# Graph layers: directed convolutions and multi-head attention over 256-node graphs

A Trainium2 kernel in raw Bass, and a series of changes to it. Each change is traced through the code, then its result is given.

Each layer function allocates its SBUF and PSUM tensors and its semaphores, and then gives every engine its own instruction stream. `for_graphs` emits graph 0, a `Fori` loop that handles two graphs per turn, and the last graph, so buffers indexed by `parity` alternate between graphs. The sync engine issues the DMAs, TensorE does transposes and matmuls into PSUM, ScalarE does activations and the high halves of the split operands, VectorE does reductions, low halves and normalisation statistics, and GpSimd does powers, masks and elementwise adds. Counting semaphores order work across the engines: an instruction adds to a count with `then_inc`, and a consumer waits for a value computed from the graph number and, where needed, the head or tile. `release` clears a layer's semaphores and places a barrier before the next layer.

## The inputs

The reference program's inputs, by name, type and shape:

~~~text
x: float32 [32, 256, 384]
adj: float32 [32, 256, 256]
L0_gnn_W_left: float32 [384, 384]
L0_gnn_b_left: float32 [384]
L0_gnn_W_self: float32 [384, 384]
L0_gnn_b_self: float32 [384]
L0_gnn_W_right: float32 [384, 384]
L0_gnn_b_right: float32 [384]
L0_gnn_gamma: float32 [384]
L0_gnn_beta: float32 [384]
L1_gnn_Wq: float32 [384, 384]
L1_gnn_bq: float32 [384]
L1_gnn_Wk: float32 [384, 384]
L1_gnn_bk: float32 [384]
L1_gnn_Wv: float32 [384, 384]
L1_gnn_bv: float32 [384]
L1_gnn_beta: float32 []
L2_gnn_Wq: float32 [384, 384]
L2_gnn_Wk: float32 [384, 384]
L2_gnn_Wv: float32 [384, 384]
L2_gnn_bv: float32 [384]
L2_gnn_Wo: float32 [384, 384]
L2_gnn_bo: float32 [384]
L3_gnn_Wl: float32 [2, 384, 384]
L3_gnn_bl: float32 [2, 384]
L3_gnn_Ws: float32 [2, 384, 384]
L3_gnn_bs: float32 [2, 384]
L3_gnn_Wr: float32 [2, 384, 384]
L3_gnn_br: float32 [2, 384]
L3_gnn_ln_w: float32 [2, 384]
L3_gnn_ln_b: float32 [2, 384]
~~~

## The kernel

This version passes the check below. Parts that the changes do not touch are left out, as marked.

~~~python
from contextlib import ExitStack
import concourse.bass as bass
from concourse import mybir
F32 = mybir.dt.float32
F32R = mybir.dt.float32r
ACT = mybir.ActivationFunctionType
ALU = mybir.AluOpType
AX = mybir.AxisListType.X
P = 128
NODES = 256
D = 384
HEADS = 12
HD = D // HEADS
RT = NODES // P
CT = D // P
PER_TILE = P // HD
LN_EPS_PRE = 1e-5
LN_EPS_GNN = 1e-12
MASKED = -9.0e15
LARGE = 3.0e38
def wait(eng, sem, value):
    if isinstance(value, int) and value <= 0:
        return
    eng.wait_ge(sem, value)
def rows(dram, b):
    return dram[bass.ds(b, 1)].rearrange("a (t p) n -> p (a t) n", p=P)
def chunks(dram):
    return dram.rearrange("(c p) n -> p c n", p=P)
def spread(vector):
    return vector.partition_broadcast(P)
def for_graphs(eng, graphs, body):
    assert graphs % 2 == 0 and graphs >= 4
    body(0, 0, True, False)
    with eng.Fori(0, graphs // 2 - 1) as turn:
        body(turn * 2 + 1, 1, False, False)
        body(turn * 2 + 2, 0, False, False)
    body(graphs - 1, 1, False, True)
def release(nc, sems):
    nc.clear_and_free_semaphores(sems)
    nc.all_engine_barrier()
def split_terms(hi, lo):
    return ((hi[0], hi[1]), (hi[0], lo[1]), (lo[0], hi[1]))
def make_constants(nc, pool, ident, upper, lower, made):
# ... lines 44 to 52 left out
    pool.affine_select(out=upper[:], in_=upper[:], compare_op=ALU.is_gt, fill=0.0, base=0,
                       pattern=[[0, RT], [-1, P]], channel_multiplier=1).then_inc(made, 1)
    pool.affine_select(out=lower[:], in_=lower[:], compare_op=ALU.is_gt, fill=0.0, base=0,
                       pattern=[[0, RT], [1, P]], channel_multiplier=-1).then_inc(made, 1)
    return 6
def digcn_layer(nc, tag, graphs, src, adj, weights, biases, gamma, beta, residual, dst, norm):
    scale = float(D) ** -0.5
    with ExitStack() as ctx:
        def sb(name, shape, dt=F32):
            return ctx.enter_context(nc.sbuf_tensor(f"{tag}_{name}", shape, dt))
        def ps(name, shape):
            return ctx.enter_context(nc.psum_tensor(f"{tag}_{name}", shape, F32))
        sems = []
        ctx.callback(lambda: release(nc, sems))
        def sem(name):
            sems.append(nc.alloc_semaphore(f"{tag}_{name}"))
            return sems[-1]
        ident = sb("ident", [P, P])
        upper = sb("upper", [P, RT, P])
        lower = sb("lower", [P, RT, P])
        w_raw = sb("w_raw", [P, 3, CT, D])
        w_hi = sb("w_hi", [P, 3, CT, D], F32R)
        w_lo = sb("w_lo", [P, 3, CT, D], F32R)
        bias = sb("bias", [P, 3, D])
        gamma_sb = sb("gamma", [P, D])
        beta_sb = sb("beta", [P, D])
        x_sb = sb("x", [P, RT, D])
        h_sb = sb("h", [P, RT, D])
        ht_hi = sb("ht_hi", [P, CT, NODES], F32R)
# ... lines 82 to 89 left out
        proj = sb("proj", [P, 3, RT, D])
        ctx_sb = sb("ctx", [P, RT, D])
        normed = sb("normed", [P, RT, D])
        scaled = sb("scaled", [P, RT, D])
        res_sb = sb("res", [P, RT, D])
        out_sb = sb("out", [P, RT, D])
        pre_stats = sb("pre_stats", [P, RT, 6])
        pre_mv = sb("pre_mv", [P, RT, 2])
        pre_var = sb("pre_var", [P, RT])
        pre_rstd = sb("pre_rstd", [P, RT])
        pre_shift = sb("pre_shift", [P, RT])
        minus_half = sb("minus_half", [P, RT])
        gate = sb("gate", [P, 2])
        neg_max = sb("neg_max", [P, RT])
        row_max = sb("row_max", [P, RT])
        exp_sum = sb("exp_sum", [P, RT])
        delta_sum = sb("delta_sum", [P, RT])
        diag = sb("diag", [P, RT])
        denom = sb("denom", [P, RT])
        inv = sb("inv", [P, RT])
        post_stats = sb("post_stats", [P, RT, 6])
        post_mv = sb("post_mv", [P, RT, 2])
        post_sq = sb("post_sq", [P, RT])
        post_full = sb("post_full", [P, RT])
        post_var = sb("post_var", [P, RT])
# ... lines 115 to 160 left out
        def _(sp):
            def load_front(b):
                if norm:
                    wait(sp, h_ready, 2 * b)
                    sp.dma_start(x_sb[:], rows(src, b)).then_inc(x_loaded, 16)
                else:
                    wait(sp, ht_ready, 2 * b)
                    sp.dma_start(h_sb[:], rows(src, b)).then_inc(h_ready, 16)
            def load_adj(b):
                wait(sp, delta_made, 2 * b)
                sp.dma_start(adj_sb[:], rows(adj, b)).then_inc(adj_loaded, 16)
            def load_res(b):
                wait(sp, out_made, b)
                sp.dma_start(res_sb[:], rows(residual, b)).then_inc(res_loaded, 16)
            def store(b):
                sp.wait_ge(out_made, b + 1)
                sp.dma_start(rows(dst, b), out_sb[:]).then_inc(stored, 16)
            load_front(0)
            for m in range(3):
                sp.dma_start(w_raw[:, m], chunks(weights[m])).then_inc(w_loaded, 16)
            load_adj(0)
            for m in range(3):
                sp.dma_start(bias[:, m], spread(biases[m])).then_inc(vec_loaded, 16)
            sp.dma_start(gamma_sb[:], spread(gamma)).then_inc(vec_loaded, 16)
            sp.dma_start(beta_sb[:], spread(beta)).then_inc(vec_loaded, 16)
            load_front(1)
            if residual is not None:
# ... lines 188 to 203 left out
        def _(pool):
            made = make_constants(nc, pool, ident, upper, lower, consts_made)
            assert made == n_consts
            pool.memset(minus_half[:], -0.5).then_inc(half_made, 1)
            pool.wait_ge(half_made, 1)
            pool.wait_ge(vec_loaded, 16 * 5)
            def pre_power(b):
                if norm:
                    pool.wait_ge(pre_steps, 5 * b + 4)
                    pool.tensor_tensor(pre_rstd[:], pre_var[:], minus_half[:], ALU.pow).then_inc(pre_pow, 1)
            def post_power(b):
                pool.wait_ge(post_steps, 9 * b + 7)
                pool.tensor_tensor(post_pow[:], post_var[:], minus_half[:], ALU.pow).then_inc(post_pow_made, 1)
            def affine(b):
                g = gamma_sb[:].unsqueeze(1).to_broadcast([P, RT, D])
                a = beta_sb[:].unsqueeze(1).to_broadcast([P, RT, D])
                pool.wait_ge(normed_made, 2 * b + 2)
                pool.tensor_tensor(scaled[:], normed[:], g, ALU.mult).then_inc(gamma_done, 1)
                pool.wait_ge(gamma_done, b + 1)
                wait(pool, out_made, b)
                pool.tensor_tensor(scaled[:], scaled[:], a, ALU.add).then_inc(beta_done, 1)
            def graph(b, parity, first, last):
                if not first:
                    post_power(b - 1)
                if not last:
                    pre_power(b + 1)
                if not first:
                    affine(b - 1)
# ... lines 232 to 236 left out
        def _(act):
            for m in range(3):
                act.wait_ge(w_loaded, 48)
                nc.scalar.copy(w_hi[:, m], w_raw[:, m]).then_inc(w_hi_made, 1)
            def normalise(b):
                if norm:
                    act.wait_ge(pre_steps, 5 * b + 5)
                    wait(act, ht_ready, 2 * b)
                    for t in range(RT):
                        nc.scalar.activation(h_sb[:, t], x_sb[:, t], ACT.Relu, bias=pre_shift[:, t:t + 1],
                                             scale=pre_rstd[:, t:t + 1]).then_inc(h_ready, 1)
            def split_ht(b):
                for n, (c0, c1) in enumerate(((0, 2), (2, 3))):
                    act.wait_ge(ht_ready, 2 * b + n + 1)
                    nc.scalar.copy(ht_hi[:, c0:c1], ht_ps[n][:, 0:c1 - c0]).then_inc(ht_hi_made, 1)
            def exponentials(b):
                act.wait_ge(max_steps, 2 * b + 2)
                wait(act, inv_steps, 2 * b)
                for t in range(RT):
                    nc.scalar.activation(exp_sb[:, t], u_ps[:, t], ACT.Exp, bias=neg_max[:, t:t + 1], scale=scale,
                                         accum_out=exp_sum[:, t:t + 1]).then_inc(exp_made, 1)
            def post_normalise(b):
                act.wait_ge(post_steps, 9 * b + 9)
                wait(act, gamma_done, b)
                for t in range(RT):
                    nc.scalar.activation(normed[:, t], ctx_sb[:, t], ACT.Identity, bias=post_shift[:, t:t + 1],
                                         scale=post_scale[:, t:t + 1]).then_inc(normed_made, 1)
            def graph(b, parity, first, last):
                exponentials(b)
                if not last:
                    normalise(b + 1)
                if not first:
                    post_normalise(b - 1)
                if not last:
                    split_ht(b + 1)
# ... lines 272 to 276 left out
        def _(dve):
            for m in range(3):
                dve.wait_ge(w_hi_made, m + 1)
                nc.vector.tensor_tensor(w_lo[:, m], w_raw[:, m], w_hi[:, m].bitcast(F32),
                                        ALU.subtract).then_inc(w_split, 1)
            dve.wait_ge(vec_loaded, 16 * 5)
            dve.wait_ge(consts_made, n_consts)
            def pre_norm(b):
                if not norm:
                    return
                dve.wait_ge(x_loaded, 16 * b + 16)
                for t in range(RT):
                    last_stats = nc.vector.bn_stats(pre_stats[:, t], x_sb[:, t])
                last_stats.then_inc(pre_steps, 1)
                dve.wait_ge(pre_steps, 5 * b + 1)
                wait(dve, h_ready, 2 * b)
                nc.vector.memset(gate[:, 0:1], 0.0)
                for t in range(RT):
                    nc.vector.bn_aggr(pre_mv[:, t], pre_stats[:, t]).then_inc(pre_steps, 1)
                dve.wait_ge(pre_steps, 5 * b + 3)
                nc.vector.tensor_scalar(pre_var[:], pre_mv[:, :, 1], LN_EPS_PRE, None, ALU.add).then_inc(pre_steps, 1)
            def pre_norm_end(b):
                if not norm:
                    return
                dve.wait_ge(pre_pow, b + 1)
                nc.vector.scalar_tensor_tensor(out=pre_shift[:], in0=pre_mv[:, :, 0], scalar=-1.0, in1=pre_rstd[:],
                                               op0=ALU.mult, op1=ALU.mult).then_inc(pre_steps, 1)
            def split_ht(b):
                for n, (c0, c1) in enumerate(((0, 2), (2, 3))):
                    dve.wait_ge(ht_hi_made, 2 * b + n + 1)
                    nc.vector.tensor_tensor(ht_lo[:, c0:c1], ht_ps[n][:, 0:c1 - c0], ht_hi[:, c0:c1].bitcast(F32),
                                            ALU.subtract).then_inc(ht_split, 1)
            def maxima(b):
                dve.wait_ge(u_ready, b + 1)
                nc.vector.tensor_reduce(row_max[:], u_ps[:], AX, ALU.max).then_inc(max_steps, 1)
                dve.wait_ge(max_steps, 2 * b + 1)
                nc.vector.tensor_scalar(neg_max[:], row_max[:], -scale, None, ALU.mult).then_inc(max_steps, 1)
            def add_self(b):
                for t in range(RT):
                    dve.wait_ge(ctx_ready, 2 * b + t + 1)
                    nc.vector.scalar_tensor_tensor(out=ctx_sb[:, t], in0=proj[:, 1, t], scalar=diag[:, t:t + 1],
                                                   in1=ctx_ps[t][:, 0:D], op0=ALU.mult,
                                                   op1=ALU.add).then_inc(ctx_made, 1)
                dve.wait_ge(ctx_made, 2 * b + 2)
                for t in range(RT):
                    nc.vector.bn_stats(post_stats[:, t], ctx_sb[:, t]).then_inc(post_steps, 1)
                dve.wait_ge(post_steps, 9 * b + 2)
                nc.vector.memset(gate[:, 1:2], 0.0)
                for t in range(RT):
                    nc.vector.bn_aggr(post_mv[:, t], post_stats[:, t]).then_inc(post_steps, 1)
                dve.wait_ge(post_steps, 9 * b + 4)
                nc.vector.tensor_tensor(post_sq[:], post_mv[:, :, 1], inv[:], ALU.mult).then_inc(post_steps, 1)
                dve.wait_ge(post_steps, 9 * b + 5)
                nc.vector.tensor_tensor(post_full[:], post_sq[:], inv[:], ALU.mult).then_inc(post_steps, 1)
                dve.wait_ge(post_steps, 9 * b + 6)
                nc.vector.tensor_scalar(post_var[:], post_full[:], LN_EPS_GNN, None, ALU.add).then_inc(post_steps, 1)
            def add_self_end(b):
                dve.wait_ge(post_pow_made, b + 1)
                nc.vector.tensor_tensor(post_scale[:], post_pow[:], inv[:], ALU.mult).then_inc(post_steps, 1)
                dve.wait_ge(post_steps, 9 * b + 8)
                nc.vector.scalar_tensor_tensor(out=post_shift[:], in0=post_mv[:, :, 0], scalar=-1.0,
                                               in1=post_scale[:], op0=ALU.mult, op1=ALU.mult).then_inc(post_steps, 1)
            def weigh(b):
                dve.wait_ge(adj_loaded, 16 * b + 16)
                for t in range(RT):
                    dve.wait_ge(exp_made, 2 * b + t + 1)
# ... lines 343 to 345 left out
                for t in range(RT):
                    nc.vector.tensor_tensor_reduce(diag_junk[:, t], delta[:, t, t * P:(t + 1) * P], ident[:], 1.0, 0.0,
                                                   ALU.mult, ALU.add, diag[:, t:t + 1]).then_inc(diag_made, 1)
                nc.vector.scalar_tensor_tensor(out=denom[:], in0=exp_sum[:], scalar=1e-10, in1=delta_sum[:],
                                               op0=ALU.mult, op1=ALU.add).then_inc(inv_steps, 1)
                dve.wait_ge(inv_steps, 2 * b + 1)
                nc.vector.reciprocal(inv[:], denom[:]).then_inc(inv_steps, 1)
            def store_proj(b, n):
                m, t = n // RT, n % RT
                dve.wait_ge(proj_ready, 6 * b + n + 1)
                nc.vector.tensor_tensor(proj[:, m, t], proj_ps[n % 2][:, 0:D], bias[:, m],
                                        ALU.add).then_inc(proj_stored, 1)
            def store_dt(b):
                dve.wait_ge(dt_ready, b + 1)
                nc.vector.tensor_tensor(left_t[:], dt_ps[:, 0:2], upper[:], ALU.mult).then_inc(dt_stored, 1)
                nc.vector.tensor_tensor(right_t[:], dt_ps[:, 0:2], lower[:], ALU.mult).then_inc(dt_stored, 1)
                nc.vector.tensor_copy(off_t[:], dt_ps[:, 2:4]).then_inc(dt_stored, 1)
            def finish(b):
                dve.wait_ge(beta_done, b + 1)
                wait(dve, stored, 16 * b)
                if residual is None:
                    nc.vector.tensor_scalar(out_sb[:], scaled[:], 0.0, None, ALU.max).then_inc(out_made, 1)
                else:
                    dve.wait_ge(res_loaded, 16 * b + 16)
                    nc.vector.scalar_tensor_tensor(out=out_sb[:], in0=scaled[:], scalar=0.0, in1=res_sb[:],
                                                   op0=ALU.max, op1=ALU.add).then_inc(out_made, 1)
# ... lines 372 to 399 left out
        def _(pe):
            pe.wait_ge(consts_made, n_consts)
            def transpose_h(b):
                pe.wait_ge(h_ready, h_per * (b + 1))
                for c in range(CT):
                    for t in range(RT):
                        done = nc.tensor.transpose(ht_ps[c // 2][:, c % 2, t * P:(t + 1) * P],
                                                   h_sb[:, t, c * P:(c + 1) * P], ident[:])
                    if c > 0:
                        done.then_inc(ht_ready, 1)
# ... lines 410 to 430 left out
            def transpose_delta(b):
                pe.wait_ge(delta_made, 2 * b + 2)
                wait(pe, dt_stored, 3 * b)
                for n, (j, i) in enumerate(((0, 0), (1, 1), (1, 0), (0, 1))):
                    done = nc.tensor.transpose(dt_ps[:, n], delta[:, i, j * P:(j + 1) * P], ident[:])
                done.then_inc(dt_ready, 1)
# ... lines 437 to 446 left out
            transpose_h(0)
            pe.wait_ge(w_split, 3)
            def graph(b, parity, first, last):
                scores(b)
                project(b)
                transpose_delta(b)
                if not last:
                    transpose_h(b + 1)
                attend(b)
            for_graphs(pe, graphs, graph)
def mha_layer(nc, tag, graphs, src, adj, weights, qk_bias, v_bias, beta, w_out, out_bias, scale, dst):
    masked = beta is not None
    mats = 3 if w_out is None else 4
    groups = HEADS // PER_TILE
    with ExitStack() as ctx:
        def sb(name, shape, dt=F32):
            return ctx.enter_context(nc.sbuf_tensor(f"{tag}_{name}", shape, dt))
        def ps(name, shape):
            return ctx.enter_context(nc.psum_tensor(f"{tag}_{name}", shape, F32))
        sems = []
        ctx.callback(lambda: release(nc, sems))
        def sem(name):
            sems.append(nc.alloc_semaphore(f"{tag}_{name}"))
            return sems[-1]
        ident = sb("ident", [P, P])
        w_hi = sb("w_hi", [P, mats, CT, D], F32R)
        w_lo = sb("w_lo", [P, mats, CT, D], F32R)
        w_raw = sb("w_raw", [P, CT, D])
        qk_bias_sb = sb("qk_bias", [P, 2, CT])
        v_bias_sb = sb("v_bias", [P, D])
        beta_raw = sb("beta_raw", [P, 1])
        beta_sb = sb("beta", [P, 1])
        out_bias_sb = sb("out_bias", [P, D])
        x_sb = sb("x", [P, RT, D])
        h_sb = sb("h", [P, RT, D])
        ht_hi = sb("ht_hi", [P, CT, NODES], F32R)
# ... lines 483 to 494 left out
        exp_sum = [sb(f"exp_sum{n}", [P, HEADS, RT]) for n in range(2)]
        inv = sb("inv", [P, HEADS, RT])
        att_t = sb("att_t", [P, CT, NODES])
        att = sb("att", [P, RT, D])
        res_sb = sb("res", [P, RT, D])
        out_sb = sb("out", [P, RT, D])
        stats = sb("stats", [P, RT, 6])
        mv = sb("mv", [P, RT, 2])
        var = sb("var", [P, RT])
        rstd = sb("rstd", [P, RT])
        shift = sb("shift", [P, RT])
        minus_half = sb("minus_half", [P, RT])
        gate = sb("gate", [P, HEADS + 1])
        if not masked:
            fold = [sb(f"fold{n}", [P, PER_TILE * RT, NODES >> (n + 1)]) for n in range(7)]
            neg_sum = [sb(f"neg_sum{n}", [P, HEADS, RT, 1]) for n in range(2)]
            sum_counts = sb("sum_counts", [P, HEADS, RT])
            keep = sb("keep", [P, HEADS, RT])
            inv_sum = sb("inv_sum", [P, HEADS, RT])
            att_t_hi = sb("att_t_hi", [P, CT, NODES], F32R)
            att_t_lo = sb("att_t_lo", [P, CT, NODES], F32R)
            res_bias = sb("res_bias", [P, RT, D])
        s_ps = [ps(f"s_ps{n}", [P, RT, NODES]) for n in range(2)]
        t_ps = [ps(f"t_ps{n}", [P, RT, NODES]) for n in range(2)]
        o_ps = ps("o_ps", [P, 512])
# ... lines 520 to 572 left out
        def ahead(b, parity, s):
            return (b, parity, s) if s < HEADS else (b + 1, 1 - parity, s - HEADS)
        def feature(s):
            place, chunk = s // CT, s % CT
            return chunk * P + place * HD
        def ring(parity, s):
            return (parity + s // PER_TILE) % 2 * PER_TILE + s % PER_TILE
        @block.sync
        def _(sp):
            def load_x(b):
                wait(sp, h_ready, 2 * b)
                sp.dma_start(x_sb[:], rows(src, b)).then_inc(x_loaded, 16)
            def load_adj(b):
                wait(sp, sbias_made, b)
                sp.dma_start(adj_sb[:], rows(adj, b)).then_inc(adj_loaded, 16)
            def load_res(b):
                wait(sp, out_made if masked else res_bias_made, b)
                sp.dma_start(res_sb[:], rows(src, b)).then_inc(res_loaded, 16)
            def stack(b, parity):
                wait(sp, scores_ready, HEADS * (b - 1))
                sp.wait_ge(qk_split, 6 * b + 6)
                for place in range(PER_TILE):
                    rows_of = parts[HD * place:HD * (place + 1)]
                    for n, part, which in ((0, slice(0, 3, 2), slice(0, 2)),
                                           (1, slice(0, 1), slice(0, 1)),
                                           (1, slice(3, 4), slice(1, 2)),
                                           (2, slice(1, 2), slice(0, 1)),
                                           (2, slice(2, 3), slice(1, 2))):
                        sp.dma_start(stacks[parity][HD * n:HD * (n + 1), place, :, which].bitcast(F32),
                                     rows_of[:, :, part].bitcast(F32)).then_inc(stacked[place], 16)
            def store(b):
                sp.wait_ge(out_made, out_per * b + out_per)
                sp.dma_start(rows(dst, b), out_sb[:]).then_inc(stored, 16)
            load_x(0)
            for m in range(mats):
                wait(sp, w_split, m)
                sp.dma_start(w_raw[:], chunks(w_out if m == 3 else weights[m])).then_inc(w_loaded, 16)
                if m == 0:
                    load_adj(0)
                    sp.dma_start(v_bias_sb[:], spread(v_bias)).then_inc(vec_loaded, 16)
                    if masked:
                        for n in range(2):
                            sp.dma_start(qk_bias_sb[:, n], qk_bias[n]).then_inc(vec_loaded, 16)
                        sp.dma_start(beta_raw[:], spread(beta)).then_inc(vec_loaded, 16)
                    else:
                        sp.dma_start(out_bias_sb[:], spread(out_bias)).then_inc(vec_loaded, 16)
            load_x(1)
            load_adj(1)
# ... lines 621 to 634 left out
            for_graphs(sp, graphs, graph)
            store(graphs - 1)
            sp.wait_ge(stored, 16 * graphs)
        @block.gpsimd
        def _(pool):
            make_constants(nc, pool, ident, None, None, ident_made)
            pool.memset(minus_half[:], -0.5).then_inc(half_made, 1)
            pool.wait_ge(half_made, 1)
            def power(b):
                pool.wait_ge(stat_steps, 5 * b + 4)
                pool.tensor_tensor(rstd[:], var[:], minus_half[:], ALU.pow).then_inc(pow_made, 1)
            def make_sbias(b, parity):
                pool.wait_ge(adj_loaded, 16 * b + 16)
                wait(pool, sbias_made, b)
                pool.tensor_tensor(adj_beta[:], adj_sb[:], beta_sb[:].unsqueeze(2).to_broadcast([P, RT, NODES]),
                                   ALU.mult).then_inc(mask_steps, 1)
                pool.tensor_scalar(adj_mask[:], adj_sb[:], 0.0, MASKED / scale, ALU.is_le,
                                   ALU.mult).then_inc(mask_steps, 1)
                pool.wait_ge(mask_steps, 2 * b + 2)
                wait(pool, scores_read, 2 * HEADS * (b - 1))
                pool.tensor_tensor(sbias[parity][:], adj_mask[:], adj_beta[:], ALU.add).then_inc(sbias_made, 1)
            def fold_scores(b, parity, g):
                at = ring(parity, g * PER_TILE)
                pool.wait_ge(scores_read, 2 * HEADS * b + 2 * PER_TILE * (g + 1))
                wait(pool, keep_steps, 3 * (b - 1))
                values = neg_scores[:, at:at + PER_TILE].rearrange("p h t n -> p (h t) n")
                for n in range(folds):
                    width = NODES >> (n + 1)
                    wait(pool, fold_steps, folds * groups * b + folds * g + n)
                    to = (fold[n][:] if n < folds - 1 else neg_sum[parity][:, g * PER_TILE:(g + 1) * PER_TILE]
                          .rearrange("p h t n -> p (h t) n"))
                    pool.tensor_tensor(to, values[:, :, 0:width], values[:, :, width:2 * width],
                                       ALU.add).then_inc(fold_steps, 1)
                    values = to
            def add_out_bias(b):
                pool.wait_ge(res_loaded, 16 * b + 16)
                wait(pool, out_made, out_per * b)
                pool.tensor_tensor(res_bias[:], res_sb[:], out_bias_sb[:].unsqueeze(1).to_broadcast([P, RT, D]),
                                   ALU.add).then_inc(res_bias_made, 1)
            def add_res(b):
                pool.wait_ge(att_made, 2 * b + 2)
                pool.wait_ge(res_loaded, 16 * b + 16)
                wait(pool, stored, 16 * b)
                pool.tensor_tensor(out_sb[:], att[:], res_sb[:], ALU.add).then_inc(out_made, 1)
# ... lines 679 to 682 left out
            else:
                pool.wait_ge(vec_loaded, 16 * vectors)
            def graph(b, parity, first, last):
                if not last:
# ... lines 687 to 704 left out
        def _(act):
            for m in range(mats):
                act.wait_ge(w_loaded, 16 * (m + 1))
                nc.scalar.copy(w_hi[:, m], w_raw[:]).then_inc(w_hi_made, 1)
            act.wait_ge(vec_loaded, 16 * vectors)
            def normalise(b):
                act.wait_ge(stat_steps, 5 * b + 5)
                wait(act, ht_ready, 2 * b)
                for t in range(RT):
                    nc.scalar.activation(h_sb[:, t], x_sb[:, t], ACT.Relu, bias=shift[:, t:t + 1],
                                         scale=rstd[:, t:t + 1]).then_inc(h_ready, 1)
            def split_ht(b):
                for n, (c0, c1) in enumerate(((0, 2), (2, 3))):
                    act.wait_ge(ht_ready, 2 * b + n + 1)
                    nc.scalar.copy(ht_hi[:, c0:c1].rearrange("p c n -> p (c n)"),
                                   f_ps[n][:, 0:(c1 - c0) * NODES]).then_inc(ht_hi_made, 1)
# ... lines 721 to 732 left out
            def exponentials(b, parity, s):
                wait(act, pt_ready, HEADS * b + s - 3)
                if s == 0:
                    wait(act, inv_made, b - 1)
                for t in range(RT):
                    act.wait_ge(scores_read, 2 * HEADS * b + 2 * s + t + 1)
                    nc.scalar.activation(probs[:, s % 4, t], neg_scores[:, ring(parity, s), t], ACT.Exp,
                                         bias=neg_max[parity][:, s, t:t + 1], scale=-1.0,
                                         accum_out=exp_sum[parity][:, s, t:t + 1]).then_inc(exp_made, 1)
            def store_pt(b, parity, s):
                act.wait_ge(pt_ready, HEADS * b + s + 1)
                wait(act, mixed, groups * b + s // PER_TILE - 1)
                nc.scalar.copy(probs_t[:, ring(parity, s)], t_ps[s % 2][:]).then_inc(pt_stored_act, 1)
            def store_mix(b, g):
                act.wait_ge(mixed, groups * b + g + 1)
                wait(act, c_ready, 2 * b)
                nc.scalar.copy(att_t[:, g], o_ps[:, 0:NODES]).then_inc(mix_stored, 1)
            def split_att(b):
                wait(act, y_ready, 2 * b)
                for n, (c0, c1) in enumerate(((0, 2), (2, 3))):
                    act.wait_ge(at_ready, 2 * b + n + 1)
                    nc.scalar.copy(att_t_hi[:, c0:c1].rearrange("p c n -> p (c n)"),
                                   f_ps[n][:, 0:(c1 - c0) * NODES]).then_inc(at_hi_made, 1)
# ... lines 756 to 783 left out
        def _(dve):
            if masked:
                dve.wait_ge(vec_loaded, 16 * vectors)
                nc.vector.tensor_scalar(beta_sb[:], beta_raw[:], 1.0 / scale, None, ALU.mult).then_inc(beta_scaled, 1)
            for m in range(mats):
                dve.wait_ge(w_hi_made, m + 1)
                nc.vector.tensor_tensor(w_lo[:, m], w_raw[:], w_hi[:, m].bitcast(F32),
                                        ALU.subtract).then_inc(w_split, 1)
            dve.wait_ge(vec_loaded, 16 * vectors)
            def norm_start(b):
                dve.wait_ge(x_loaded, 16 * b + 16)
                for t in range(RT):
                    last_stats = nc.vector.bn_stats(stats[:, t], x_sb[:, t])
                last_stats.then_inc(stat_steps, 1)
                dve.wait_ge(stat_steps, 5 * b + 1)
                wait(dve, h_ready, 2 * b)
                nc.vector.memset(gate[:, HEADS:], 0.0)
                for t in range(RT):
                    nc.vector.bn_aggr(mv[:, t], stats[:, t]).then_inc(stat_steps, 1)
                dve.wait_ge(stat_steps, 5 * b + 3)
                nc.vector.tensor_scalar(var[:], mv[:, :, 1], LN_EPS_PRE, None, ALU.add).then_inc(stat_steps, 1)
            def norm_end(b):
                dve.wait_ge(pow_made, b + 1)
                nc.vector.scalar_tensor_tensor(out=shift[:], in0=mv[:, :, 0], scalar=-1.0, in1=rstd[:],
                                               op0=ALU.mult, op1=ALU.mult).then_inc(stat_steps, 1)
            def split_ht(b):
                for n, (c0, c1) in enumerate(((0, 2), (2, 3))):
                    dve.wait_ge(ht_hi_made, 2 * b + n + 1)
                    nc.vector.tensor_tensor(ht_lo[:, c0:c1].rearrange("p c n -> p (c n)"),
                                            f_ps[n][:, 0:(c1 - c0) * NODES],
                                            ht_hi[:, c0:c1].rearrange("p c n -> p (c n)").bitcast(F32),
                                            ALU.subtract).then_inc(ht_split, 1)
            def split_qk(b, t):
                for n in range(2):
                    dve.wait_ge(qk_hi_made, 6 * b + 2 * t + n + 1)
                    to, bank, high = parts[:, t, 2 * n + 1], f_ps[n][:, 0:NODES], parts[:, t, 2 * n].bitcast(F32)
                    if masked:
                        nc.vector.scalar_tensor_tensor(out=to, in0=bank, scalar=qk_bias_sb[:, n, t:t + 1], in1=high,
                                                       op0=ALU.add, op1=ALU.subtract).then_inc(qk_split, 1)
                    else:
                        nc.vector.tensor_tensor(to, bank, high, ALU.subtract).then_inc(qk_split, 1)
            def store_v(b, parity):
                wait(dve, mixed, groups * (b - 1))
                for t in range(RT):
                    dve.wait_ge(v_ready, 2 * b + t + 1)
                    nc.vector.tensor_tensor(v_sb[parity][:, t], f_ps[t][:, 0:D], v_bias_sb[:],
                                            ALU.add).then_inc(v_stored, 1)
            def make_sbias(b, parity):
                dve.wait_ge(adj_loaded, 16 * b + 16)
                nc.vector.tensor_scalar(sbias[parity][:], adj_sb[:], 1.0 / scale, None, ALU.mult).then_inc(sbias_made, 1)
            def read_scores(b, parity, s):
                if s == 0:
                    dve.wait_ge(sbias_made, b + 1)
                wait(dve, exp_made, 2 * (HEADS * b + s - 7))
                if not masked and s % PER_TILE == 0:
                    wait(dve, fold_steps, folds * (groups * b + s // PER_TILE - 1))
                dve.wait_ge(scores_ready, HEADS * b + s + 1)
                nc.vector.memset(gate[:, s:s + 1], 0.0)
                for t in range(RT):
                    nc.vector.tensor_tensor_reduce(neg_scores[:, ring(parity, s), t], s_ps[s % 2][:, t],
                                                   sbias[parity][:, t], -scale, LARGE, ALU.add, ALU.min,
                                                   neg_max[parity][:, s, t:t + 1]).then_inc(scores_read, 1)
            def store_pt(b, parity, s):
                dve.wait_ge(pt_ready, HEADS * b + s + 1)
                wait(dve, mixed, groups * b + s // PER_TILE - 1)
                nc.vector.tensor_copy(probs_t[:, ring(parity, s)], t_ps[s % 2][:]).then_inc(pt_stored_dve, 1)
            def invert_sums(b, parity):
                dve.wait_ge(exp_made, 2 * HEADS * (b + 1))
                if masked:
                    nc.vector.reciprocal(inv[:], exp_sum[parity][:]).then_inc(inv_made, 1)
# ... lines 854 to 861 left out
                dve.wait_ge(keep_steps, 3 * b + 3)
                nc.vector.tensor_tensor(inv[:], keep[:], inv_sum[:], ALU.mult).then_inc(inv_made, 1)
            def store_att(b, t):
                if t == 0:
# ... lines 866 to 871 left out
                nc.vector.tensor_tensor(
                    att[:, t].rearrange("p (c j d) -> p j c d", c=CT, d=HD),
                    c_ps[:, 0:D].rearrange("p (j c d) -> p j c d", j=PER_TILE, d=HD),
                    inv[:, :, t].rearrange("p (j c) -> p j c", c=CT).unsqueeze(3).to_broadcast([P, PER_TILE, CT, HD]),
                    ALU.mult).then_inc(att_made, 1)
            def split_att(b):
                for n, (c0, c1) in enumerate(((0, 2), (2, 3))):
                    dve.wait_ge(at_hi_made, 2 * b + n + 1)
                    nc.vector.tensor_tensor(att_t_lo[:, c0:c1].rearrange("p c n -> p (c n)"),
                                            f_ps[n][:, 0:(c1 - c0) * NODES],
                                            att_t_hi[:, c0:c1].rearrange("p c n -> p (c n)").bitcast(F32),
                                            ALU.subtract).then_inc(at_split, 1)
            def finish(b, t):
                if t == 0:
                    dve.wait_ge(res_bias_made, b + 1)
                    wait(dve, stored, 16 * b)
                dve.wait_ge(y_ready, 2 * b + t + 1)
                nc.vector.tensor_tensor(out_sb[:, t], c_ps[:, 0:D], res_bias[:, t], ALU.add).then_inc(out_made, 1)
# ... lines 890 to 928 left out
            for t in range(RT):
                store_att(graphs - 1, t)
            if not masked:
                split_att(graphs - 1)
                for t in range(RT):
                    finish(graphs - 1, t)
        @block.tensor
        def _(pe):
            pe.wait_ge(ident_made, 2)
            def transpose_h(b):
                pe.wait_ge(h_ready, 2 * b + 2)
                if not masked:
                    wait(pe, at_split, 2 * (b - 2))
                for c in range(CT):
                    for t in range(RT):
                        done = nc.tensor.transpose(f_ps[c // 2][:, (c % 2 * RT + t) * P:(c % 2 * RT + t + 1) * P],
                                                   h_sb[:, t, c * P:(c + 1) * P], ident[:])
                    if c > 0:
                        done.then_inc(ht_ready, 1)
            def project_qk(b, c_out):
                if c_out == 0:
                    pe.wait_ge(ht_split, 2 * b + 2)
                for n in range(2):
                    wait(pe, qk_split, 6 * b + 2 * (c_out - 1) + n + 1 if c_out else 0)
                    for k, (left, right) in enumerate(split_terms((w_hi, ht_hi), (w_lo, ht_lo))):
                        for c in range(CT):
# ... lines 955 to 958 left out
            def project_v(b):
                for t in range(RT):
                    pe.wait_ge(qk_split, 6 * b + 5 + t)
                    for k, (left, right) in enumerate(split_terms((ht_hi, w_hi), (ht_lo, w_lo))):
                        for c in range(CT):
                            done = nc.tensor.matmul(f_ps[t][:, 0:D], left[:, c, t * P:(t + 1) * P], right[:, 2, c],
                                                    start=(k == 0 and c == 0), stop=(k == 2 and c == CT - 1))
                    done.then_inc(v_ready, 1)
            def make_scores(b, parity, s):
# ... lines 968 to 972 left out
                for t in range(RT):
                    done = nc.tensor.matmul(s_ps[s % 2][:, t], stack[0:joined, place, chunk, 0, t * P:(t + 1) * P],
                                            stack[0:joined, place, chunk, 1], start=True, stop=True)
                done.then_inc(scores_ready, 1)
            def transpose_probs(b, s):
                pe.wait_ge(exp_made, 2 * (HEADS * b + s + 1))
                wait(pe, (pt_stored_dve, pt_stored_act)[s % 2], (HEADS // 2) * b + s // 2)
                for k in range(RT):
                    for t in range(RT):
                        done = nc.tensor.transpose(t_ps[s % 2][:, k, t * P:(t + 1) * P],
                                                   probs[:, s % 4, t, k * P:(k + 1) * P], ident[:])
                done.then_inc(pt_ready, 1)
# ... lines 985 to 998 left out
            def turn_rows(b, t):
                if t == 0:
                    pe.wait_ge(mix_stored, groups * (b + 1))
                    if not masked:
                        wait(pe, out_made, 2 * b)
                wait(pe, att_made, 2 * b + t)
                for g in range(groups):
                    done = nc.tensor.transpose(c_ps[:, g * P:(g + 1) * P], att_t[:, g, t * P:(t + 1) * P], ident[:])
                done.then_inc(c_ready, 1)
# ... lines 1008 to 1016 left out
            def project_out(b, t):
                if t == 0:
                    pe.wait_ge(at_split, 2 * b + 2)
                wait(pe, out_made, 2 * b + t)
                for k, (left, right) in enumerate(split_terms((att_t_hi, w_hi), (att_t_lo, w_lo))):
# ... lines 1022 to 1047 left out
            transpose_h(0)
            pe.wait_ge(w_split, mats)
            for c in range(CT):
                project_qk(0, c)
# ... lines 1052 to 1062 left out
def program(nc, ins, out):
    graphs = ins["x"].shape[0]
    x, adj = ins["x"], ins["adj"]
    def between(name):
        return nc.dram_tensor(name, (graphs, NODES, D), F32, kind="Internal").ap()
    def g(layer, *names):
        return [ins[f"{layer}_gnn_{n}"] for n in names]
# ... lines 1070 to 1083 left out
TURNED = ("L0_gnn_W_left", "L0_gnn_W_self", "L0_gnn_W_right", "L2_gnn_Wq", "L2_gnn_Wk", "L2_gnn_Wv", "L2_gnn_Wo",
          "L3_gnn_Wl", "L3_gnn_Ws", "L3_gnn_Wr")
COLUMNS = ("L1_gnn_bq", "L1_gnn_bk")
# ... lines 1087 to 1097 left out
def build(arrays):
    import concourse.bacc as bacc
    nc = bacc.Bacc("TRN2", target_bir_lowering=False, num_devices=1)
    ins = {name: nc.dram_tensor(f"in_{name}", a.shape, F32, kind="ExternalInput").ap() for name, a in arrays.items()}
    out = nc.dram_tensor("out", arrays["x"].shape, F32, kind="ExternalOutput").ap()
    program(nc, ins, out)
    return nc
def kernel(**inputs):
    from concourse.bass_utils import run_bass_kernel_spmd
    arrays = lay_out(inputs)
    nc = build(arrays)
    got = run_bass_kernel_spmd(nc, [{f"in_{name}": a for name, a in arrays.items()}], core_ids=[0])
    return got.results[0]["out"]
~~~

## The check

Each version is built for the chip and then run in the instruction-level simulator with its race detector on. The run must end, and the outputs must be finite and agree with the reference within bounds. A version can fail by a data race (a PSUM bank conflict among them), a semaphore race, a deadlock, NaN or inf, wrong values, a read of memory that it has not written, or a refusal by the build. The simulator fills memory that was never written with NaN and refuses most reads of bytes that still belong to an earlier tile.

## Change 1, to the kernel above

~~~diff
--- before.py
+++ after.py
@@ -797,7 +797,6 @@
                 last_stats.then_inc(stat_steps, 1)
                 dve.wait_ge(stat_steps, 5 * b + 1)
                 wait(dve, h_ready, 2 * b)
-                nc.vector.memset(gate[:, HEADS:], 0.0)
                 for t in range(RT):
                     nc.vector.bn_aggr(mv[:, t], stats[:, t]).then_inc(stat_steps, 1)
                 dve.wait_ge(stat_steps, 5 * b + 3)
@@ -838,7 +837,6 @@
                 if not masked and s % PER_TILE == 0:
                     wait(dve, fold_steps, folds * (groups * b + s // PER_TILE - 1))
                 dve.wait_ge(scores_ready, HEADS * b + s + 1)
-                nc.vector.memset(gate[:, s:s + 1], 0.0)
                 for t in range(RT):
                     nc.vector.tensor_tensor_reduce(neg_scores[:, ring(parity, s), t], s_ps[s % 2][:, t],
                                                    sbias[parity][:, t], -scale, LARGE, ALU.add, ALU.min,
~~~

The change deletes the two `memset` writes to `gate` in `mha_layer`, one in `norm_start` and one in `read_scores`, leaving the waits before them. Two things are to be checked: whether `bn_aggr` into `mv` still starts only after the waits on `stat_steps` and `h_ready`, and whether each `tensor_tensor_reduce` into `neg_scores` and `neg_max` still starts only after the waits on `exp_made`, `fold_steps` and `scores_ready`.

In `norm_start` and `norm_end` one graph adds 5 to `stat_steps`: one from `last_stats`, two from the `bn_aggr` pair, one from `var` and one from `shift`. The lines `dve.wait_ge(stat_steps, 5 * b + 1)` and `wait(dve, h_ready, 2 * b)` stay ahead of the `bn_aggr` loop. The deleted `memset` carried no `then_inc`, so no count moves. The Trainium skill's PSUM page calls VectorE's queue strict FIFO, so the first `bn_aggr`, now the instruction right behind the waits, is held by them, and the second stands behind it.

In `read_scores`, `ring` gives 8 slots. The count `2 * (HEADS * b + s - 7)` covers both exponentials of the head eight places back, the slot's last user. The `fold_steps` count covers the group two back, and `HEADS * b + s + 1` covers this head's matmuls. All three waits precede the first `tensor_tensor_reduce`, which takes `s_ps[s % 2]` and `sbias`, not `gate`. Both reductions therefore start with free slots and finished scores.

Verdict: it passes the check.

Result: the version passed the check.

## Change 2, to the kernel above

~~~diff
--- before.py
+++ after.py
@@ -646,10 +646,9 @@
             def make_sbias(b, parity):
                 pool.wait_ge(adj_loaded, 16 * b + 16)
                 wait(pool, sbias_made, b)
-                pool.tensor_tensor(adj_beta[:], adj_sb[:], beta_sb[:].unsqueeze(2).to_broadcast([P, RT, NODES]),
-                                   ALU.mult).then_inc(mask_steps, 1)
                 pool.tensor_scalar(adj_mask[:], adj_sb[:], 0.0, MASKED / scale, ALU.is_le,
                                    ALU.mult).then_inc(mask_steps, 1)
+                pool.tensor_scalar(adj_beta[:], adj_sb[:], beta_sb[:, 0:1], None, ALU.mult).then_inc(mask_steps, 1)
                 pool.wait_ge(mask_steps, 2 * b + 2)
                 wait(pool, scores_read, 2 * HEADS * (b - 1))
                 pool.tensor_tensor(sbias[parity][:], adj_mask[:], adj_beta[:], ALU.add).then_inc(sbias_made, 1)
~~~

In the masked `make_sbias`, the change computes `adj_mask` first and forms `adj_beta` with a `tensor_scalar` on `beta_sb[:, 0:1]` instead of a broadcast `tensor_tensor`. Two things are to be checked: whether the per-partition scalar is read after `beta_sb` is written and gives the same product, and whether `mask_steps` reaching `2 * b + 2` still covers both `adj_mask` and `adj_beta` before the add into `sbias`.

`beta_sb` is `sb("beta", [P, 1])`, an F32 column that VectorE writes once, with `.then_inc(beta_scaled, 1)`, ahead of its weight splits. The diff touches no line outside `make_sbias`. There the read of `beta_sb` moves from the first instruction to the second, so every line in front of the old read is also in front of the new one. The old operand repeated one element per partition over 2 × 256 columns through `to_broadcast([P, RT, NODES])`. The operand `beta_sb[:, 0:1]` is that same element as a per-partition scalar, so each output is still one multiply of the same two numbers.

`mask_steps` gains one count from the `adj_mask` instruction and one from the `adj_beta` instruction, 2 per graph. The value `2 * b + 2` is the full total through graph `b`, so it is reached only with both complete, in whichever order they run. The add into `sbias[parity]` comes after that wait. The next graph overwrites both buffers behind `wait(pool, sbias_made, b)`, which counts the add that read them.

Verdict: it passes the check.

Result: the version passed the check.

## Change 3, on top of change 1

~~~diff
--- before.py
+++ after.py
@@ -99,7 +99,7 @@
         pre_rstd = sb("pre_rstd", [P, RT])
         pre_shift = sb("pre_shift", [P, RT])
         minus_half = sb("minus_half", [P, RT])
-        gate = sb("gate", [P, 2])
+        gate = sb("gate", [P, 1])
         neg_max = sb("neg_max", [P, RT])
         row_max = sb("row_max", [P, RT])
         exp_sum = sb("exp_sum", [P, RT])
@@ -290,7 +290,7 @@
                 last_stats.then_inc(pre_steps, 1)
                 dve.wait_ge(pre_steps, 5 * b + 1)
                 wait(dve, h_ready, 2 * b)
-                nc.vector.memset(gate[:, 0:1], 0.0)
+                nc.vector.memset(gate[:], 0.0)
                 for t in range(RT):
                     nc.vector.bn_aggr(pre_mv[:, t], pre_stats[:, t]).then_inc(pre_steps, 1)
                 dve.wait_ge(pre_steps, 5 * b + 3)
@@ -321,7 +321,7 @@
                 for t in range(RT):
                     nc.vector.bn_stats(post_stats[:, t], ctx_sb[:, t]).then_inc(post_steps, 1)
                 dve.wait_ge(post_steps, 9 * b + 2)
-                nc.vector.memset(gate[:, 1:2], 0.0)
+                nc.vector.memset(gate[:], 0.0)
                 for t in range(RT):
                     nc.vector.bn_aggr(post_mv[:, t], post_stats[:, t]).then_inc(post_steps, 1)
                 dve.wait_ge(post_steps, 9 * b + 4)
@@ -504,7 +504,7 @@
         rstd = sb("rstd", [P, RT])
         shift = sb("shift", [P, RT])
         minus_half = sb("minus_half", [P, RT])
-        gate = sb("gate", [P, HEADS + 1])
+        gate = sb("gate", [P, 1])
         if not masked:
             fold = [sb(f"fold{n}", [P, PER_TILE * RT, NODES >> (n + 1)]) for n in range(7)]
             neg_sum = [sb(f"neg_sum{n}", [P, HEADS, RT, 1]) for n in range(2)]
@@ -797,6 +797,7 @@
                 last_stats.then_inc(stat_steps, 1)
                 dve.wait_ge(stat_steps, 5 * b + 1)
                 wait(dve, h_ready, 2 * b)
+                nc.vector.memset(gate[:], 0.0)
                 for t in range(RT):
                     nc.vector.bn_aggr(mv[:, t], stats[:, t]).then_inc(stat_steps, 1)
                 dve.wait_ge(stat_steps, 5 * b + 3)
@@ -837,6 +838,7 @@
                 if not masked and s % PER_TILE == 0:
                     wait(dve, fold_steps, folds * (groups * b + s // PER_TILE - 1))
                 dve.wait_ge(scores_ready, HEADS * b + s + 1)
+                nc.vector.memset(gate[:], 0.0)
                 for t in range(RT):
                     nc.vector.tensor_tensor_reduce(neg_scores[:, ring(parity, s), t], s_ps[s % 2][:, t],
                                                    sbias[parity][:, t], -scale, LARGE, ALU.add, ALU.min,
~~~

The change restores the two `memset` writes in `mha_layer` and shrinks `gate` to one column in both layers, so that every `memset` writes the same bytes. Two things are to be checked: whether successive writes of `gate` from `read_scores` and `norm_start` are ordered against each other, and whether those from `pre_norm` and `add_self` in `digcn_layer` are ordered too.

`gate` in `mha_layer` is now `[P, 1]`, so every `memset(gate[:], 0.0)` in `read_scores` writes the same 4 bytes per partition, and none has a `then_inc`. Take heads 0 and 1 of graph 0. For head 1 the `exp_made` count is 2 * (0 + 1 - 7) = -12, so `wait` returns. `sbias_made` is asked only at `s == 0`, `fold_steps` only at `s % PER_TILE == 0`. What remains is `scores_ready` >= 2, which TensorE adds after matmuls into `s_ps[1]`, while head 0 is reduced from `s_ps[0]`. That count does not record head 0's `memset`, so two writes of one location are unordered. A `norm_start` write stands behind `stat_steps`, raised by a `bn_stats` just ahead of it.

In `digcn_layer`, `pre_norm` and `add_self` also wait for their own `bn_stats` (`5 * b + 1`, `9 * b + 2`), so earlier VectorE writes are finished there.

On a chip both racing writes store 0.0 and no value suffers; the check's race detector still refuses the pair.

Verdict: it fails with a data race.

Result: the version failed with a data race.

~~~text
RaceCondition: Single-core race (core 0)
WRITE(l1_gate) without proper synchronization with prior op WRITE(l1_gate) which is DVE instruction #1401, but this WRITE is only synchronized with DVE instructions through #1398.
Prior Instruction I-2297 : DVE Memset wait:S[l1_scores_ready]>=1 out=[dt.float32@l1_gate_set:[[1, 128], [1, 1]]] mode=Const constant=0 
Current Instruction I-2301 : DVE Memset wait:S[l1_scores_ready]>=2 out=[dt.float32@l1_gate_set:[[1, 128], [1, 1]]] mode=Const constant=0 
~~~

## Change 4, to the kernel above

~~~diff
--- before.py
+++ after.py
@@ -290,7 +290,7 @@
                 last_stats.then_inc(pre_steps, 1)
                 dve.wait_ge(pre_steps, 5 * b + 1)
                 wait(dve, h_ready, 2 * b)
-                nc.vector.memset(gate[:, 0:1], 0.0)
+                nc.vector.memset(gate[:], 0.0)
                 for t in range(RT):
                     nc.vector.bn_aggr(pre_mv[:, t], pre_stats[:, t]).then_inc(pre_steps, 1)
                 dve.wait_ge(pre_steps, 5 * b + 3)
~~~

The change widens the `memset` in `pre_norm` of `digcn_layer` from the first column of `gate` to both columns. Two things are to be checked: whether this write is ordered against the `add_self` write of `gate[:, 1:2]`, which it now overlaps, and whether the `bn_aggr` writes of `pre_mv` still follow the waits on `pre_steps` and `h_ready`.

`pre_norm` issues two `bn_stats`, and the second carries `last_stats.then_inc(pre_steps, 1)`. Then `dve.wait_ge(pre_steps, 5 * b + 1)` holds VectorE until that instruction has finished. Any `add_self` write of `gate[:, 1:2]` issued earlier lies ahead of it in a queue that the Trainium skill's PSUM page calls strict FIFO, and the kernel already lets the second `bn_stats` answer for the first. So that write is complete when the two-column `memset` starts. In the other direction, `add_self` waits for `post_steps` >= `9 * b + 2`, raised by its own two `bn_stats`, before it writes column 1. An earlier `pre_norm` write is finished by then. Column 1 is ordered whichever comes first.

One graph adds 1 + 2 + 1 + 1 = 5 to `pre_steps`, so `5 * b + 1` names this graph's statistics. `h_ready` at `2 * b` counts the two Relu activations of each earlier graph, and these waited for `pre_shift`, the last reader of `pre_mv`. Both waits stand above the `memset`, which adds no count, so both `bn_aggr` stay behind them.

Verdict: it passes the check.

Result: the version passed the check.

## Change 5, on top of change 4

~~~diff
--- before.py
+++ after.py
@@ -290,7 +290,7 @@
                 last_stats.then_inc(pre_steps, 1)
                 dve.wait_ge(pre_steps, 5 * b + 1)
                 wait(dve, h_ready, 2 * b)
-                nc.vector.memset(gate[:], 0.0)
+                nc.vector.memset(gate[:, 0:1], 0.0)
                 for t in range(RT):
                     nc.vector.bn_aggr(pre_mv[:, t], pre_stats[:, t]).then_inc(pre_steps, 1)
                 dve.wait_ge(pre_steps, 5 * b + 3)
@@ -838,7 +838,7 @@
                 if not masked and s % PER_TILE == 0:
                     wait(dve, fold_steps, folds * (groups * b + s // PER_TILE - 1))
                 dve.wait_ge(scores_ready, HEADS * b + s + 1)
-                nc.vector.memset(gate[:, s:s + 1], 0.0)
+                nc.vector.memset(gate[:], 0.0)
                 for t in range(RT):
                     nc.vector.tensor_tensor_reduce(neg_scores[:, ring(parity, s), t], s_ps[s % 2][:, t],
                                                    sbias[parity][:, t], -scale, LARGE, ALU.add, ALU.min,
~~~

The change narrows the `memset` in `pre_norm` back to `gate[:, 0:1]`, and widens the one in `read_scores` of `mha_layer` to all of `gate`. Two things are to be checked: whether the `read_scores` writes of `gate` for successive `s` are ordered against one another, and whether they are ordered against the `norm_start` write of `gate[:, HEADS:]`.

`gate` in `mha_layer` is `[P, HEADS + 1]`, 13 columns. The version it starts from gave head `s` the single column `s`; now every head's `memset(gate[:], 0.0)` covers all 13. Follow graph 0. Head 0 writes `gate`, and its `memset` carries no `then_inc`. At head 1 the `exp_made` count is 2 * (0 + 1 - 7) = -12, which `wait` drops. The `sbias_made` line needs `s == 0` and the `fold_steps` line needs `s % PER_TILE == 0`, so neither applies. Only `scores_ready` >= 2 remains, a TensorE count raised by matmuls into `s_ps[1]`, a bank that head 0 does not read. It does not record the completion of head 0's `memset`, so the second write of these columns is unordered against the first.

The `norm_start` write of column 12 waits for `stat_steps` >= `5 * b + 1`, raised by a `bn_stats` issued just before it, so it follows finished earlier writes. In `pre_norm`, column 0 is again apart from column 1 of `add_self`.

Both racing writes store 0.0, so a chip would keep the same bytes; the race detector counts the pair all the same.

Verdict: it fails with a data race.

Result: the version failed with a data race.

~~~text
RaceCondition: Single-core race (core 0)
WRITE(l1_gate) without proper synchronization with prior op WRITE(l1_gate) which is DVE instruction #1401, but this WRITE is only synchronized with DVE instructions through #1398.
Prior Instruction I-2297 : DVE Memset wait:S[l1_scores_ready]>=1 out=[dt.float32@l1_gate_set:[[13, 128], [1, 13]]] mode=Const constant=0 
Current Instruction I-2301 : DVE Memset wait:S[l1_scores_ready]>=2 out=[dt.float32@l1_gate_set:[[13, 128], [1, 13]]] mode=Const constant=0 
~~~

## Change 6, to the kernel above

~~~diff
--- before.py
+++ after.py
@@ -321,7 +321,7 @@
                 for t in range(RT):
                     nc.vector.bn_stats(post_stats[:, t], ctx_sb[:, t]).then_inc(post_steps, 1)
                 dve.wait_ge(post_steps, 9 * b + 2)
-                nc.vector.memset(gate[:, 1:2], 0.0)
+                nc.vector.memset(gate[:], 0.0)
                 for t in range(RT):
                     nc.vector.bn_aggr(post_mv[:, t], post_stats[:, t]).then_inc(post_steps, 1)
                 dve.wait_ge(post_steps, 9 * b + 4)
~~~

The change widens the `memset` in `add_self` of `digcn_layer` from the second column of `gate` to both columns. Two things are to be checked: whether this write is ordered against the `pre_norm` write of `gate[:, 0:1]`, which it now overlaps, and whether the `bn_aggr` writes of `post_mv` still follow the `post_steps` wait that covers both `bn_stats`.

`add_self` issues two `bn_stats`, each with `then_inc(post_steps, 1)`, and then `dve.wait_ge(post_steps, 9 * b + 2)` holds VectorE until both are finished. A `pre_norm` write of `gate[:, 0:1]` issued earlier lies ahead of those `bn_stats`, and the Trainium skill's PSUM page gives VectorE a strict FIFO queue; `last_stats` in `pre_norm` shows the kernel already letting a later instruction answer for an earlier one. So column 0 is settled before the wide `memset` starts. A `pre_norm` write issued later waits for `pre_steps` >= `5 * b + 1`, raised by its own `bn_stats`, which stands behind the wide write. With `norm` false, `pre_norm` returns before writing.

One graph adds 2 for `bn_stats`, 2 for `bn_aggr`, 3 for `post_sq`, `post_full` and `post_var`, and 2 for `post_scale` and `post_shift`, 9 in all. Reaching `9 * b + 2` therefore needs every step of the earlier graphs, including `post_shift`, the last reader of `post_mv`, and both new `bn_stats`. The wait stands above the `memset`, which adds no count, so both `bn_aggr` read finished `post_stats`.

Verdict: it passes the check.

Result: the version passed the check.
